# A change to a kernel

A Trainium2 kernel in raw Bass. Each change is traced through the code before it is run; then its result is given, and at the end why.

## The kernel

This version passes the check below. Parts that the changes do not touch are left out, as marked.

~~~python
import itertools
from contextlib import ExitStack
import concourse.bass as bass
from concourse import mybir
ALU = mybir.AluOpType
ACT = mybir.ActivationFunctionType
AX = mybir.AxisListType
F32 = mybir.dt.float32
F32R = mybir.dt.float32r
BF16 = mybir.dt.bfloat16
FP16 = mybir.dt.float16
I32 = mybir.dt.int32
U16 = mybir.dt.uint16
N = 1250
T = 125
NT = N // T
E = 40000
CH = 125
NCH = E // CH
CG = 4
REM_R = 4
LANES = 128
NRUN = NCH // CG
EQ = 4
EJ = NCH // EQ
R = 3
WD = 25
NW = N // WD
WT = T // WD
KEY = R * WD
BANK = NT // 2
MAGIC = 12582912.0
EXACT = 4096.0
WITHIN = "the kernel's own arithmetic keeps 0 <= lo < hi <= NRUN: hi = max(last + 1, 1), lo <= hi - 1"
H = 12
HH = H // 2
HD = 64
# ... lines 38 to 42 left out
NOEDGE = 1e30
A1_K = 2 * H
ROWS = [(0, 418), (418, 416), (834, 416)]
def count_matrices(nc, io, dram, csum, nbr, a1_high, a1_low, a2_col, a_rows, under, stored, proj_out, rows_out, ident):
    stage, csf, xs, xT, res, iota_key, row, rowp, num = under
    with ExitStack() as ctx:
        sb = lambda name, shape, dt: ctx.enter_context(nc.sbuf_tensor(name, shape, dt))
        ps = lambda name, shape, dt: ctx.enter_context(nc.psum_tensor(name, shape, dt))
        sem = lambda name: ctx.enter_context(nc.semaphore(name))
# ... lines 52 to 63 left out
        wst = sb("window_start", [NW, 2], F32)
        hit = sb("hits", [NW, 3, NRUN], F32)
        rng = sb("ranges", [NW, 4], F32)
# ... lines 67 to 84 left out
        row_in = sem("row_in"); rem_ready = sem("rem_ready"); consts = sem("consts"); dv = sem("dv")
        rng_ready = sem("rng_ready")
# ... lines 87 to 97 left out
        def tile_staged(eng, tt, b):
            eng.wait_ge(evac[0], (tt * WT + (3, WT)[b]) * 2)
            eng.wait_ge(evac[1], (tt * WT + (2, WT)[b]) * 2)
        def run_range(eng, w):
            both = nc.s_assert_within(eng.value_load(tab[0:1, bass.ds(w, 1)]), 0, NRUN * 128 + NRUN,
                                      skip_runtime_bounds_check_because=WITHIN)
            return (nc.s_assert_within(eng.snap(both >> 7), 0, NRUN - 1, skip_runtime_bounds_check_because=WITHIN),
                    nc.s_assert_within(eng.snap(both & 127), 1, NRUN, skip_runtime_bounds_check_because=WITHIN))
        block = ctx.enter_context(nc.Block())
        @block.sync
        def _(sp):
            for n, name in enumerate(("src", "dst", "edge_type_3")):
                sp.dma_start(raw[:, n], io[name].rearrange("(q j p) -> j q p", q=EQ, j=EJ)).then_inc(raw_in, 16)
            for b in range(2):
                sp.dma_start(wfc2[:, b], io["L0_gnn_W_fc"]).then_inc(w_in, 16)
                sp.dma_start(wres2[:, b], io["L0_gnn_W_res"]).then_inc(w_in, 16)
            sp.dma_start(attn[0:H, :], io["L0_gnn_attn_l"]).then_inc(w_in, 16)
            sp.dma_start(attn[H:2 * H, :], io["L0_gnn_attn_r"]).then_inc(w_in, 16)
            sp.dma_start(xs[:], io["x"][0:T, :]).then_inc(x_in, 16)
            sp.wait_ge(ends_ready, 2)
            with nc.allow_non_contiguous_dma(reason="640 numbers"):
                sp.dma_start(dram["ends"].rearrange("m (q j) -> j m q", q=EQ), ends[:]).then_inc(ends_out, 16)
            sp.wait_ge(ends_out, 16)
            for m in range(2):
                sp.dma_start(row[:, m], dram["ends"][m:m + 1, :].to_broadcast([NW, NCH])).then_inc(row_in, 16)
# ... lines 123 to 129 stand in the diff
                    sp.dma_start(xs[:], io["x"][bass.ds((g + 1) * T, T), :]).then_inc(x_in, 16)
                sp.wait_ge(proj_kept, g * 5 + 5)
                sp.dma_start(dram["res"][bass.ds(g * T, T), :], res[:].rearrange("p m f -> p (m f)")).then_inc(proj_out, 16)
# ... lines 133 to 149 stand in the diff
            counted = dict(allow_small_or_imprecise_dtypes=True)
            nc.gpsimd.memset(u[:], 0.0).then_inc(cleared, 1)
            nc.gpsimd.memset(wresT[:], 0.0).then_inc(cleared, 1)
            nc.gpsimd.iota(iota_rem[:], [[1, T], [0, CG]], channel_multiplier=0, **counted).then_inc(consts, 1)
            nc.gpsimd.iota(iota_key[:], [[R * N, NT], [N, R], [1, WD]], channel_multiplier=0, **counted).then_inc(consts, 1)
            nc.gpsimd.iota(minus_w[:], [[-WD, NW]], channel_multiplier=0, **counted).then_inc(consts, 1)
            nc.gpsimd.iota(num[:, 0], [[1, NRUN]], base=1, channel_multiplier=0, **counted).then_inc(consts, 1)
            nc.gpsimd.iota(num[:, 1], [[-1, NRUN]], base=NRUN, channel_multiplier=0, **counted).then_inc(consts, 1)
            nc.gpsimd.iota(wst[:], [[WD - 1, 2]], channel_multiplier=WD, **counted).then_inc(consts, 1)
            nc.gpsimd.memset(oh_rem[:, :, T + 1:LANES, :], 0.0).then_inc(consts, 1)
            nc.gpsimd.memset(oh_rem[:, :, T:T + 1, :], 1.0).then_inc(consts, 1)
            nc.gpsimd.memset(nob[:], NOEDGE).then_inc(consts, 1)
            nc.gpsimd.memset(zero[:], 0.0).then_inc(consts, 1)
            for g in range(NT):
                pool.wait_ge(proj_kept, 5 * g + 5)
                if g:
                    pool.wait_ge(rows_out, 32 * g)
# ... lines 167 to 170 left out
        def _(dve):
# ... lines 172 to 174 left out
            nc.vector.tensor_scalar(stile[:], flt[:, 0], float((1 - T) / 2), 1.0 / T, ALU.add, ALU.mult).then_inc(magic, 1)
# ... lines 176 to 180 left out
            nc.vector.scalar_tensor_tensor(out=rem[:], in0=stile[:], scalar=-float(T), in1=flt[:, 0],
                                           op0=ALU.mult, op1=ALU.add).then_inc(keyed, 1)
            nc.vector.scalar_tensor_tensor(out=key[:], in0=stile[:], scalar=float(R), in1=flt[:, 2],
                                           op0=ALU.mult, op1=ALU.add).then_inc(magic, 1)
            dve.wait_ge(magic, 4)
            nc.vector.scalar_tensor_tensor(out=key[:], in0=key[:], scalar=float(N), in1=flt[:, 1],
                                           op0=ALU.mult, op1=ALU.add).then_inc(keyed, 1)
            nc.vector.tensor_reduce(ends[:, 0], flt[:, 1], AX.X, ALU.min).then_inc(ends_ready, 1)
            nc.vector.tensor_reduce(ends[:, 1], flt[:, 1], AX.X, ALU.max).then_inc(ends_ready, 1)
# ... lines 190 to 204 left out
                dve.wait_ge(turned, m + 1)
                nc.vector.tensor_copy(edge[:, m], tp[0:CH, m, 0:NCH]).then_inc(edges_ready, 1)
# ... lines 207 to 241 stand in the diff
            dve.wait_ge(edges_ready, 2)
            items = [dve.alloc_register(f"items_dve{p}") for p in range(2)]
            for p in range(2):
                dve.reg_mov(items[p], 0)
            def one_hots(tt, i):
                w, p = tt * (2 * WT) + i, i % 2
                with dve.Fori(*run_range(dve, w)) as q:
                    n = dve.snap(items[p])
                    for b in range(CG):
                        dve.wait_ge(oh_used[p][b], n)
                        c = q * CG + b
                        nc.vector.tensor_scalar(oh_key[:, p, b], iota_key[:].rearrange("e s r d -> e (s r d)"),
                                                edge[:, 1, bass.ds(c, 1)], minus_w[:, bass.ds(w, 1)],
                                                ALU.subtract, ALU.is_equal).then_inc(oh_ready[p][b], 1)
                    dve.reg_add(items[p], items[p], 1)
            def add_counts(tt, b):
                tile_staged(dve, tt, b)
# ... lines 259 to 261 left out
                nc.vector.tensor_tensor(csf[:], stage[0:T, b, 0], stage[0:T, b, 1], ALU.add).then_inc(half, 1)
                dve.wait_ge(half, g + 1)
                nc.vector.tensor_tensor(csf[:], csf[:], stage[0:T, b, 2], ALU.add).then_inc(summed, 1)
            def tile(tt, b, before=None):
                for i in range(WT):
                    one_hots(tt, b * WT + i)
                    if i == 1 and before:
                        add_counts(*before)
# ... lines 270 to 292 left out
            def tile(tt, b):
                g = tt * 2 + b
                act.wait_ge(stored[b], tt * (16 * (R + 1)))
                if not (isinstance(g, int) and g == 0):
                    act.wait_ge(summed, g - 1)
                for i in range(WT):
                    w = b * WT + i
                    act.wait_ge(win_full[w % 2], tt * WT + w // 2 + 1)
                    for m in range(2):
                        nc.scalar.copy(
                            stage[:, b, :, m * BANK:(m + 1) * BANK, i * WD:(i + 1) * WD],
                            win[0:T + 1, w % 2, m, 0:BANK * KEY].rearrange("p (s r d) -> p r s d", s=BANK, r=R)
                        ).then_inc(evac[w % 2], 1)
                    if i == 0:
                        keep_turned(g)
                    if i == 2:
                        keep_products(g)
# ... lines 310 to 328 left out
        def _(pe):
            pe.wait_ge(keyed, 2)
            for m, ed in enumerate((rem[:], key[:])):
                for q in range(EQ):
                    ins = nc.tensor.transpose(tp[0:CH, m, q * EJ:(q + 1) * EJ], ed[:, q], ident[0:EJ, 0:EJ])
# ... lines 334 to 351 left out
            def window(tt, w):
# ... lines 353 to 358 left out
                with pe.Fori(lo, hi) as q:
                    n = pe.snap(items[p])
                    for b in range(CG):
                        pe.wait_ge(oh_ready[p][b], n + 1)
                        for m in range(2):
                            ins = nc.tensor.matmul(win[:, p, m, 0:BANK * KEY], oh_rem[:, bass.ds(q, 1), :, b].rearrange("e q s -> e (q s)"),
# ... lines 365 to 369 left out
            def turn_x(g):
# ... lines 371 to 374 left out
                for k in range(KX):
                    ins = nc.tensor.transpose(tp[:, k // 3, (k % 3) * T:(k % 3 + 1) * T],
# ... lines 377 to 383 left out
            def scores(g):
                for k in range(KX):
                    nc.tensor.matmul(sc[0:T, 0, 0:2 * H], xT[:, k // 3, k % 3], u[:, k], start=k == 0, stop=k == KX - 1)
                for k in range(KX):
                    ins = nc.tensor.matmul(sc[0:H, 1, 0:T], u[:, k, 0:H], xT[:, k // 3, k % 3],
                                           start=k == 0, stop=k == KX - 1)
                ins.then_inc(proj_done, 1)
            def turn_sum(tt, b, last=False):
# ... lines 392 to 395 left out
                for s in range(NT):
                    ins = nc.tensor.transpose(tp[0:T, s // 4, (s % 4) * T:(s % 4 + 1) * T], csf[:, s],
                                              ident[0:T, 0:T])
                ins.then_inc(turned_c, 1)
            def tile(tt, b):
                g = tt * 2 + b
                for i in range(WT):
                    window(tt, b * WT + i)
                    if i == 0:
                        turn_x(g)
                    if i == 1:
                        residual(g)
                        scores(g)
# ... lines 409 to 417 left out
def identity(nc, ident):
    with nc.semaphore("id_zero") as id_zero, nc.semaphore("id_done") as id_done, nc.Block() as block:
        @block.gpsimd
        def _(pool):
            nc.gpsimd.memset(ident[:], 0.0).then_inc(id_zero, 1)
            pool.wait_ge(id_zero, 1)
            nc.gpsimd.affine_select(out=ident[:], in_=ident[:], compare_op=ALU.not_equal, fill=1.0, base=0,
# ... lines 425 to 435 stand in the diff
    with ExitStack() as ctx:
        sb = lambda name, shape, dt: ctx.enter_context(nc.sbuf_tensor(name, shape, dt))
        ps = lambda name, shape, dt: ctx.enter_context(nc.psum_tensor(name, shape, dt))
        sem = lambda name: ctx.enter_context(nc.semaphore(name))
        pw = sb("pw", [T, 3, N], F32)
        lowb = sb("low_spread", [T, 2, N], F32)
        junk = sb("junk", [T, 2, N], BF16)
        wfc = sb("wfc", [HD, HD], F32)
        wfcT = sb("wfcT", [HD + 1, HD + 1], F32)
        tops = sb("tops", [T, NU], F32)
        steps = sb("bias_steps", [T, 7, NT], F32)
        lows_of = sb("low_cols", [T, 2, 3, NT], F32)
        pick = sb("pick_rows", [128, H + 1], F32R)
        row = sb("low_rows", [3 * NT, T], F32)
        den = sb("den", [T, 2, NT // 2], F32)
        rden = sb("rden", [T, 2, NT // 2], F32)
        nt = sb("nt", [T, NT], I32)
        ntf = sb("ntf", [T, NT], F32)
        over = nbr.rearrange("p t n -> p (t n)").bitcast(F32)
        kind = over[:, 0:NT * 96].rearrange("p (t k) -> p t k", t=NT)
# ... lines 456 to 464 stand in the diff
        pc = ps("head_sums", [128, 3 * 512], F32)
        po = pc[0:HD + 1]
        pd = pc[:, 0:512]
        turned_low = pc[0:3 * NT, N:N + T]
        turned_emb = spreads[:, 384:384 + R]
        sums = spreads[0:T, 0:1024].rearrange("p (m c) -> p m c", m=2)[:, :, 0:NT // 2 * (HD + 1)].rearrange(
            "p m (t f) -> p m t f", f=HD + 1)
        small_in = sem("small_in"); picked = sem("picked"); deg_in = sem("deg_in"); emb_turned = sem("emb_turned"); emb_kept = sem("emb_kept"); wfc_in = sem("wfc_in"); x_in = [sem(f"x_in{b}") for b in range(2)]
        res_in = sem("res_in")
        low_out = sem("low_out"); low_in = [sem(f"low_in{b}") for b in range(2)]
        r1_in = [sem(f"r1_in{b}") for b in range(2)]; r1_set = sem("r1_set"); widened = sem("widened"); zed = sem("zed")
# ... lines 476 to 482 stand in the diff
        o_kept = sem("o_kept"); o_turned = sem("o_turned"); denned = sem("denned"); shared = sem("shared")
        res_added = sem("res_added")
        block = ctx.enter_context(nc.Block())
        @block.sync
        def _(sp):
            def load_x(h):
                if h >= 2:
                    sp.wait_ge(x_in[h % 2], 16 * (h // 2))
                sp.dma_start(x[:, :, h, 0:HD], io["x"][:, h * HD:(h + 1) * HD].rearrange("(t p) f -> p t f", p=T)
                             ).then_inc(x_in[h % 2], 16)
            def spread_low(h):
                sp.wait_ge(low_kept, h + 1)
                sp.dma_start(dram["low"][h].rearrange("m (t p) -> (m t) p", p=T), row[:]).then_inc(low_out, 16)
# ... lines 496 to 498 left out
                sp.dma_start(a_rows[rows_of(h), :], dram["low"][h, 0:2]).then_inc(r1_in[h % 2], 16)
                if h >= 2:
                    sp.wait_ge(zed, (h - 1) * NT)
# ... lines 502 to 527 stand in the diff
        def _(pool):
            counted = dict(allow_small_or_imprecise_dtypes=True)
            nc.gpsimd.tensor_tensor(pick[0:A1_K, 0:H], ident[0:A1_K, 0:H], ident[0:A1_K, H:2 * H], ALU.add).then_inc(picked, 1)
            nc.gpsimd.tensor_scalar(pick[0:66, H:H + 1], ident[0:66, 0:1], 0.0, 1.0, ALU.mult, ALU.add).then_inc(picked, 1)
# ... lines 532 to 535 left out
            def lows(h):
                a2, at, n = a2_col[:, :, h], [steps[:, j] for j in range(7)], h * 8
                pool.wait_ge(maxed, (h + 1) * NT)
                pool.wait_ge(low_ready, 3 * h)
                nc.gpsimd.tensor_tensor(at[0], tops[:, h * NT:(h + 1) * NT], a2, ALU.add).then_inc(bias_step, 1)
                nc.gpsimd.tensor_scalar(at[5], a2, SLOPE, None, ALU.mult).then_inc(bias_step, 1)
                pool.wait_ge(bias_step, n + 1)
                nc.gpsimd.tensor_scalar(at[1], at[0], 0.0, 1.0 - SLOPE, ALU.max, ALU.mult).then_inc(bias_step, 1)
                nc.gpsimd.tensor_scalar(at[2], at[0], SLOPE, None, ALU.mult).then_inc(bias_step, 1)
                pool.wait_ge(bias_step, n + 4)
                nc.gpsimd.tensor_tensor(at[3], at[1], at[2], ALU.add).then_inc(bias_step, 1)
                nc.gpsimd.tensor_scalar(at[4], at[0], -GONE, None, ALU.is_gt).then_inc(bias_step, 1)
                pool.wait_ge(bias_step, n + 6)
                nc.gpsimd.tensor_tensor(at[3], at[3], at[4], ALU.mult).then_inc(bias_step, 1)
# ... lines 550 to 556 left out
                nc.gpsimd.tensor_copy(high.bitcast(F32R), at[6]).then_inc(low_ready, 1)
                pool.wait_ge(low_ready, 3 * h + 2)
# ... lines 559 to 571 stand in the diff
                    pool.wait_ge(res_in, 16)
                at = res[:, :, h * HD:(h + 1) * HD]
                nc.gpsimd.tensor_tensor(at, share.rearrange("p m t f -> p (m t) f"), at, ALU.add).then_inc(res_added, 1)
            def kinds_and_zeros():
                pool.wait_ge(maxed, NU)
# ... lines 577 to 581 left out
                nc.gpsimd.memset(emb_cols[:], 0.0).then_inc(kinds, 1)
                pool.wait_ge(kinds, 4)
                nc.gpsimd.memset(hot_rows[64:TY].bitcast(F32), 0.0).then_inc(kinds, 1)
# ... lines 585 to 587 left out
            for u in range(NU):
# ... lines 589 to 592 left out
                if s == 3 and h >= 2:
                    add(h - 2)
                if s == 5 and h == H - 2:
                    kinds_and_zeros()
            add(H - 2)
            add(H - 1)
        @block.scalar
        def _(act):
# ... lines 601 to 611 stand in the diff
                nc.scalar.copy(row[:], turned_low).then_inc(low_kept, 1)
            def keep_sums(h):
                act.wait_ge(summed, (h + 1) * NT)
# ... lines 615 to 626 stand in the diff
                h, s = divmod(u, NT)
                if u + 1 < NU:
                    bend(u + 1)
                exponent(u)
                if s == 2 and h:
                    keep_sums(h - 1)
                    if h + 1 < H:
                        keep_low(h + 1)
            keep_sums(H - 1)
        @block.vector
# ... lines 637 to 655 stand in the diff
                nc.vector.tensor_copy(ntf[:], nt[:]).then_inc(dc, 1)
                nc.vector.tensor_copy(kinds_at, kinds_at.bitcast(I32)).then_inc(dc, 1)
                dve.wait_ge(dc, 4)
                nc.vector.tensor_tensor(hot[:], kind[:, :, 0:TY],
                                        ntf[:, :, None].to_broadcast([T, NT, TY]), ALU.is_equal)
                nc.vector.tensor_scalar(hot_rows[0:64], kinds_at, kind_col[:], None, ALU.is_equal)
            def emb_columns():
                dve.wait_ge(emb_turned, 1)
                for c in range(3):
                    nc.vector.tensor_copy(emb_cols[:, c * 32:c * 32 + R], turned_emb).then_inc(emb_kept, 1)
            def best(u):
                h, t = divmod(u, NT)
# ... lines 668 to 685 stand in the diff
                nc.vector.tensor_scalar(den[:], sums[:, :, :, HD], 1e-30, None, ALU.max).then_inc(denned, 1)
                dve.wait_ge(denned, 2 * h + 1)
                nc.vector.reciprocal(rden[:], den[:]).then_inc(denned, 1)
                dve.wait_ge(denned, 2 * h + 2)
                dve.wait_ge(res_added, h)
                nc.vector.tensor_tensor(share, sums[:, :, :, 0:HD],
                                        rden[:, :, :, None].to_broadcast([T, 2, NT // 2, HD]), ALU.mult).then_inc(shared, 1)
            for t in range(NT):
                best(t)
# ... lines 695 to 730 stand in the diff
                    ins = nc.tensor.matmul(r1[:, o:o + w], pick[at, H:H + 1].to_broadcast([2, T]),
                                           a_rows[at, o:o + w].bitcast(F32R), start=True, stop=True)
                ins.then_inc(r1_set, 1)
            def turn_low(h):
                pe.wait_ge(low_ready, 3 * h + 3)
                pe.wait_ge(low_kept, h)
                nc.tensor.transpose(turned_low, lows_of[:, h % 2].rearrange("p m t -> p (m t)"), ident[0:T, 0:T]).then_inc(low_turned, 1)
            def gather(u):
                h, s = divmod(u, NT)
                pe.wait_ge(weighed, u + 1)
                if s == 0:
                    pe.wait_ge(x_in[h % 2], 16 * (h // 2 + 1))
                    if h == 0:
                        pe.wait_ge(ones, 1)
                    pe.wait_ge(o_kept, h)
# ... lines 746 to 752 stand in the diff
            def turn_sums(h):
                pe.wait_ge(o_kept, h + 1)
                pe.wait_ge(maxed, min(h + 4, H) * NT)
                pe.wait_ge(shared, h)
                for t in range(NT):
                    ins = nc.tensor.matmul(sums[:, t // 5, t % 5], oT[:, t], wfcT[:], start=True, stop=True)
                ins.then_inc(o_turned, 1)
            pe.wait_ge(picked, 2)
            pe.wait_ge(rows_out, 32 * NT)
            spread(0)
            pe.wait_ge(wfc_in, 16)
# ... lines 764 to 771 stand in the diff
            for u in range(NU):
                h, s = divmod(u, NT)
# ... lines 774 to 782 left out
                if h == H - 1 and s == 3:
                    pe.wait_ge(small_in, 48)
                    pe.wait_ge(shared, H - 2)
                    nc.tensor.transpose(turned_emb, emb, ident[0:R, 0:R]).then_inc(emb_turned, 1)
# ... lines 787 to 790 left out
WIDE = max(w for _, w in ROWS)
TY = 64 + R
WS = 3
PA = 7
# ... lines 795 to 804 left out
STEPS = []
# ... lines 806 to 825 left out
LAST = STEPS[-1]
# ... lines 827 to 837 left out
def rgcn_layers(nc, io, dram, out, ident, accT, back, emb_w, g_hi, g_lo, gs, bias, hot, hot_rows, emb_cols, many,
# ... lines 839 to 841 left out
    with ExitStack() as ctx:
        sem = lambda name: ctx.enter_context(nc.semaphore(name))
        sb = lambda name, shape: ctx.enter_context(nc.sbuf_tensor(name, shape, F32))
        pb = ctx.enter_context(nc.psum_tensor("banks", [128, 8, 512], F32))
# ... lines 846 to 931 left out
        def _(pe):
            def aggregate(s, exact):
# ... lines 934 to 946 left out
                for j, (a, b) in enumerate(pairs):
                    if not exact:
                        a, b = f32(a), f32(b)
                    ins = nc.tensor.matmul(pb[0:rows, PA, 0:s.w], a, b, start=j == 0, stop=j == len(pairs) - 1)
                ins.then_inc(agg_done, 1)
            def product(s, between):
# ... lines 953 to 958 left out
                for m in range(s.mt):
# ... lines 960 to 975 left out
                    for j, (a, b) in enumerate(parts):
                        ins = nc.tensor.matmul(pb[:, m, 0:s.w], a, b, start=s.first and j == 0,
                                               stop=s.last and j == len(parts) - 1)
                ins.then_inc(prod_done, 1)
            def embed():
                pe.wait_ge(emb_in, 16 * (R + 1))
                half = D1 // 2
                for q in range(R + 1):
                    for c in range(2):
                        ins = nc.tensor.matmul(pb[0:TY, 2 * q + c, 0:half], emb_cols[:],
                                               emb_raw[:, q, c * half:(c + 1) * half], start=True, stop=True)
                ins.then_inc(emb_done, 1)
            def turn_x1(t, c):
# ... lines 989 to 995 left out
                for j in range(3):
                    ins = nc.tensor.transpose(pb[:, bank, j * T:(j + 1) * T], x1[t % 3][:, (3 * c + j) * 128:(3 * c + j + 1) * 128],
                                              ident[0:T, 0:T])
                ins.then_inc(xt_turned, 1)
            def turn_h(n, t):
                kt = STEPS[HEADS_OF[n]].kt
                for c in range(2):
# ... lines 1003 to 1007 left out
                    for j, k in enumerate(range(4 * c, min(kt, 4 * c + 4))):
                        ins = nc.tensor.transpose(pb[0:T, 6 + c, j * 128:(j + 1) * 128], accT[:, k, t * T:(t + 1) * T], ident[:])
                    ins.then_inc(h_turned, 1)
            def turn_back(c, half):
# ... lines 1012 to 1023 left out
                for j in range(3):
                    k = 3 * half + j
                    ins = nc.tensor.transpose(pb[0:w, bank, j * 128:(j + 1) * 128], accT[:, k, o:o + w], ident[:])
                ins.then_inc(back_turned, 1)
            def program(exact):
# ... lines 1029 to 1032 left out
                for s in STEPS:
                    more = STEPS[s.i + 1] if s is not LAST else None
# ... lines 1035 to 1156 left out
        def _(dve):
# ... lines 1158 to 1198 left out
            def scale(s):
# ... lines 1200 to 1292 left out
def build(nc, io, out):
    dram = {name: nc.dram_tensor("s_" + name, list(shape), F32, kind="Internal").ap() for name, shape in {
        "ends": (2, NCH), "ct": (R, N, N), "deg": (NT, R * NT * T), "x1": (N, D), "inv": (R, N),
        "res": (N, D), "low": (H, 3, N)}.items()}
    sb = nc.sbuf_tensor
    with ExitStack() as ctx:
        t = lambda name, shape, dt=F32: ctx.enter_context(sb(name, shape, dt))
        ident = t("ident", [128, 128])
        identity(nc, ident)
        with (sb("ct_stage", [T + 1, 2, R, NT, T], F32) as stage, sb("csum_f", [T, NT, T], F32) as csf, sb("x_tile", [T, D], F32) as xs,
# ... lines 1303 to 1305 left out
            under = stage, csf, xs, xT, res_tile, iota_key, row, rowp, num
        with sb("csum", [128, NT * N], F32) as c, sb("nbr", [128, NT * N], BF16) as m:
            csum, nbr = (a[0:T].rearrange("p (t n) -> p t n", t=NT) for a in (c, m))
# ... lines 1309 to 1313 left out
        hot = t("hot", [T, NT, TY], F32R)
        hot_rows = t("hot_rows", [TY, N], F32R)
        emb_cols = t("emb_cols", [128, TY])
        g_lo = t("g_lo", [128, 2, WIDE], F32R)
        gs = t("gs", [128, WIDE])
        inv = t("inv", [128, 2, WIDE])
        with sb("x1_tiles", [T, 2, D], F32) as x1_tiles, sb("bias_cols", [128, 3, KH], F32) as bias:
            pass
        a1_high = t("a1_high", [T, NT, H])
        a1_low = t("a1_low", [T, NT, H])
        a2_col = t("a2_col", [T, NT, H])
        a_rows = t("a_rows", [66, N])
        many = t("many", [1, 1], I32)
        stored = [ctx.enter_context(nc.semaphore(f"stored{b}")) for b in range(2)]
        proj_out = ctx.enter_context(nc.semaphore("proj_out"))
        rows_out = ctx.enter_context(nc.semaphore("rows_out"))
        with sb("under_y", [128, 26070], F32), sb("y", [T, YS, N], F32) as y:
            csum16 = y[:].rearrange("p u n -> p (u n)").bitcast(U16).rearrange("p (t n) -> p t n", t=NT)
        count_matrices(nc, io, dram, csum16, nbr, a1_high, a1_low, a2_col, a_rows, under, stored, proj_out, rows_out, ident)
        with sb("x", [T, NT, D1], F32) as x_place:
            share = x_place[:, :, D1 - HD:D1].rearrange("p (m t) f -> p m t f", m=2)
            x = x_place[:, :, 0:H * (HD + 1)].rearrange("p t (h f) -> p t h f", f=HD + 1)
        h_hi = t("h_hi", [T, NT, D1], F32R)
        with sb("res", [T, NT, D1], F32) as res_place:
# ... lines 1338 to 1344 stand in the diff
        ct1 = t("ct_in1", [T, NT, WIDE], F32R)
        rgcn_layers(nc, io, dram, out, ident, accT, back, emb_w, t("g_hi", [128, 2, WIDE], F32R), g_lo, gs, bias,
                    hot, hot_rows, emb_cols, many, x, res, h_hi, h_lo, (ct0, ct1), emb_raw,
                    w_hi, t("w_lo", [128, WS, D1], F32R), t("w_raw", [128, 2, D1]),
                    inv, x1_tiles)
# ... lines 1350 to 1352 left out
def kernel(**inputs):
# ... lines 1354 to 1358 left out
    io = {n: nc.dram_tensor(f"in_{n}_dram", arrays[f"in_{n}_dram"].shape,
                            mybir.dt.from_np(arrays[f"in_{n}_dram"].dtype), kind="ExternalInput").ap() for n in _INS}
    out = nc.dram_tensor("out_0_dram", (N, D), F32, kind="ExternalOutput").ap()
    build(nc, io, out)
    return run_bass_kernel_spmd(nc, [arrays], core_ids=[0]).results[0]["out_0_dram"]
~~~

## The check

Each version is built for the chip and then run in the instruction-level simulator with its race detector on. The run must end, and the outputs must be finite and agree with the reference within bounds. A version can fail by a data race, a semaphore race, a deadlock, NaN or inf, wrong values, a read of memory that it has not written, or a refusal by the build. The simulator fills memory that was never written with NaN and refuses most reads of bytes that still belong to an earlier tile.

## Change 1, to the kernel above

~~~diff
--- before.py
+++ after.py
@@ -123,7 +123,7 @@
             sp.wait_ge(rng_ready, 1)
             with nc.allow_non_contiguous_dma(reason="100 numbers"):
                 sp.dma_start(tabf[:], rng[:, 2:3]).then_inc(tab_in, 16)
-            def tile(tt, b, more=True):
+            def tile(tt, b, more=True, kept=0):
                 g = tt * 2 + b
                 if more:
                     sp.wait_ge(xt_turned, g + 1)
@@ -133,17 +133,19 @@
                 sp.wait_ge(rows_split, g * 2 + 2)
                 for m in range(2):
                     sp.dma_start(a_rows[m * H:(m + 1) * H, bass.ds(g * T, T)], splitrow[:, m]).then_inc(rows_out, 16)
-                tile_staged(sp, tt, b)
-                for r in range(R):
+                if kept < R:
+                    tile_staged(sp, tt, b)
+                for r in range(R - kept):
                     sp.dma_start(dram["ct"][r].rearrange("(s p) (u c d) -> p s u c d", p=T, c=2, d=T)[:, :, bass.ds(tt, 1), b].rearrange(
                         "p s u d -> p s (u d)"), stage[0:T, b, r]).then_inc(stored[b], 16)
-                sp.dma_start(dram["deg"][bass.ds(g, 1), :],
-                             stage[T:T + 1, b].rearrange("a r s d -> a (r s d)")).then_inc(stored[b], 16)
+                if not kept:
+                    sp.dma_start(dram["deg"][bass.ds(g, 1), :],
+                                 stage[T:T + 1, b].rearrange("a r s d -> a (r s d)")).then_inc(stored[b], 16)
             with sp.Fori(0, NT // 2 - 1) as tt:
                 tile(tt, 0)
                 tile(tt, 1)
-            tile(NT // 2 - 1, 0)
-            tile(NT // 2 - 1, 1, False)
+            tile(NT // 2 - 1, 0, kept=2)
+            tile(NT // 2 - 1, 1, more=False, kept=3)
             sp.wait_ge(rows_out, 32 * NT)
         @block.gpsimd
         def _(pool):
@@ -207,35 +209,38 @@
             nc.vector.tensor_copy(rem16[:], tp[0:CH, 0, 0:NCH]).then_inc(edges_ready, 1)
             dve.wait_ge(edges_ready, 3)
             dve.wait_ge(consts, 10)
+            def ranges():
+                dve.wait_ge(row_in, 32)
+                dve.wait_ge(consts, 10)
+                for m, op in enumerate((ALU.min, ALU.max)):
+                    nc.vector.tensor_reduce(rowp[:, m], row[:, m].rearrange("w (i c) -> w i c", c=CG), AX.X,
+                                            op).then_inc(dv, 1)
+                dve.wait_ge(dv, 2)
+                nc.vector.tensor_scalar(hit[:, 0], rowp[:, 0], wst[:, 1:2], None, ALU.is_le).then_inc(dv, 1)
+                dve.wait_ge(dv, 3)
+                nc.vector.scalar_tensor_tensor(out=hit[:, 0], in0=rowp[:, 1], scalar=wst[:, 0:1], in1=hit[:, 0],
+                                               op0=ALU.is_ge, op1=ALU.mult).then_inc(dv, 1)
+                dve.wait_ge(dv, 4)
+                for m in range(2):
+                    nc.vector.tensor_tensor(hit[:, 1 + m], hit[:, 0], num[:, m], ALU.mult).then_inc(dv, 1)
+                dve.wait_ge(dv, 6)
+                for m in range(2):
+                    nc.vector.tensor_reduce(rng[:, 2 + m:3 + m], hit[:, 1 + m], AX.X, ALU.max).then_inc(dv, 1)
+                dve.wait_ge(dv, 8)
+                nc.vector.tensor_scalar(rng[:, 1:2], rng[:, 2:3], 1.0, None, ALU.max).then_inc(dv, 1)
+                nc.vector.tensor_scalar(rng[:, 0:1], rng[:, 3:4], -1.0, float(NRUN), ALU.mult, ALU.add).then_inc(dv, 1)
+                dve.wait_ge(dv, 10)
+                nc.vector.scalar_tensor_tensor(out=rng[:, 0:1], in0=rng[:, 1:2], scalar=-1.0, in1=rng[:, 0:1],
+                                               op0=ALU.add, op1=ALU.min).then_inc(dv, 1)
+                dve.wait_ge(dv, 11)
+                nc.vector.scalar_tensor_tensor(out=rng[:, 2:3], in0=rng[:, 0:1], scalar=128.0, in1=rng[:, 1:2],
+                                               op0=ALU.mult, op1=ALU.add).then_inc(rng_ready, 1)
             for i in range(0, NRUN, REM_R):
                 nc.vector.tensor_tensor(oh_rem[:, i:i + REM_R, 0:T, :], iota_rem[:, None].to_broadcast([CH, REM_R, T, CG]),
                                         rem16[:, i * CG:(i + REM_R) * CG].rearrange("e (q c) -> e q c", c=CG)[:, :, None]
                                         .to_broadcast([CH, REM_R, T, CG]), ALU.is_equal).then_inc(rem_ready, 1)
-            dve.wait_ge(row_in, 32)
-            dve.wait_ge(consts, 10)
-            for m, op in enumerate((ALU.min, ALU.max)):
-                nc.vector.tensor_reduce(rowp[:, m], row[:, m].rearrange("w (i c) -> w i c", c=CG), AX.X,
-                                        op).then_inc(dv, 1)
-            dve.wait_ge(dv, 2)
-            nc.vector.tensor_scalar(hit[:, 0], rowp[:, 0], wst[:, 1:2], None, ALU.is_le).then_inc(dv, 1)
-            dve.wait_ge(dv, 3)
-            nc.vector.scalar_tensor_tensor(out=hit[:, 0], in0=rowp[:, 1], scalar=wst[:, 0:1], in1=hit[:, 0],
-                                           op0=ALU.is_ge, op1=ALU.mult).then_inc(dv, 1)
-            dve.wait_ge(dv, 4)
-            for m in range(2):
-                nc.vector.tensor_tensor(hit[:, 1 + m], hit[:, 0], num[:, m], ALU.mult).then_inc(dv, 1)
-            dve.wait_ge(dv, 6)
-            for m in range(2):
-                nc.vector.tensor_reduce(rng[:, 2 + m:3 + m], hit[:, 1 + m], AX.X, ALU.max).then_inc(dv, 1)
-            dve.wait_ge(dv, 8)
-            nc.vector.tensor_scalar(rng[:, 1:2], rng[:, 2:3], 1.0, None, ALU.max).then_inc(dv, 1)
-            nc.vector.tensor_scalar(rng[:, 0:1], rng[:, 3:4], -1.0, float(NRUN), ALU.mult, ALU.add).then_inc(dv, 1)
-            dve.wait_ge(dv, 10)
-            nc.vector.scalar_tensor_tensor(out=rng[:, 0:1], in0=rng[:, 1:2], scalar=-1.0, in1=rng[:, 0:1],
-                                           op0=ALU.add, op1=ALU.min).then_inc(dv, 1)
-            dve.wait_ge(dv, 11)
-            nc.vector.scalar_tensor_tensor(out=rng[:, 2:3], in0=rng[:, 0:1], scalar=128.0, in1=rng[:, 1:2],
-                                           op0=ALU.mult, op1=ALU.add).then_inc(rng_ready, 1)
+                if i == NRUN // 2:
+                    ranges()
             dve.wait_ge(tab_in, 16)
             nc.vector.tensor_copy(tab[:], tabf[:]).then_inc(tab_ready, 1)
             dve.wait_ge(tab_ready, 1)
@@ -425,11 +430,13 @@
                                     pattern=[[-1, 128]], channel_multiplier=1).then_inc(id_done, 1)
 NU = H * NT
 YS = 5
+Y_AT = [(u + 3) % YS for u in range(NU)]
+WIDENED = [6, 7, 8, 9, 0, 1, 2, 3, 4, 5]
 GONE = 1e25
 MAXIMA = [(), (), (0,), (1,), (2,), (3,), (4, 5), (6,), (7,), (8, 9)]
 SPANS = [(0, 512), (512, 512), (1024, N - 1024)]
 R1_SPANS = [(286, 512), (798, N - 798), (0, 286)]
-def attention(nc, io, dram, x, res, share, oT, cols, csum, csum16, nbr, y, stored, proj_out, rows_out, node, ident):
+def attention(nc, io, dram, stage, x, res, share, oT, cols, csum, csum16, nbr, y, stored, proj_out, rows_out, node, ident):
     a1_high, a1_low, a2_col, a_rows = cols
     rows_of = lambda h: slice(32 + 32 * (h % 2), 34 + 32 * (h % 2))
     hot, hot_rows, emb_cols, many = node
@@ -456,9 +463,10 @@
         kinds_at = over[0:64, NT * 96:NT * 96 + N]
         kind_col = sb("kind_col", [64, 1], F32)
         emb = lowb[0:R, 0, 0:128]
-        part = pw[0:NT * R, 2].rearrange("q (s d) -> q s d", s=NT)
-        deg = pw[0:NT * R, 1, 0:T]
+        part = junk[0:NT * R].rearrange("q b n -> q (b n)").bitcast(F32).rearrange("q (s d) -> q s d", s=NT)
+        deg = sb("degrees", [NT * R, T], F32)
         top_col = sb("top_col", [NT * R, 1], F32)
+        top_row = sb("top_row", [1, NT * R], F32)
         top = sb("top", [1, 1], F32)
         spreads = ps("spreads", [128, 5 * 512], F32)
         a1, r1 = spreads[0:T, 0:N], spreads[0:T, N:2 * N]
@@ -476,7 +484,7 @@
         kinds = sem("kinds"); ones = sem("x_ones"); a1_set = sem("a1_set")
         wfc_kept = sem("wfc_kept"); wfc_clear = sem("wfc_clear")
         dc = sem("dv_c0"); inv_ready = sem("inv_ready"); inv_out = sem("inv_out"); deg_turned = sem("deg_turned")
-        most_in = sem("most_in"); nodes_read = sem("nodes_read")
+        most_in = sem("most_in"); top_in = sem("top_in"); nodes_read = sem("nodes_read")
         maxed = sem("maxed"); bias_step = sem("bias_step"); low_ready = sem("low_ready"); low_turned = sem("low_turned")
         low_kept = sem("low_kept")
         bent = sem("bent"); raised = sem("raised"); weighed = sem("weighed"); summed = sem("summed_e")
@@ -502,26 +510,35 @@
                 sp.dma_start(lowb[:, h % 2], dram["low"][h, 2:3].to_broadcast([T, N])).then_inc(low_in[h % 2], 16)
             sp.dma_start(wfc[:], io["L0_gnn_W_fc"]).then_inc(wfc_in, 16)
             load_x(0)
-            for b in range(2):
-                sp.wait_ge(stored[b], 16 * (R + 1) * (NT // 2))
-            sp.wait_ge(proj_out, 16 * NT)
-            sp.dma_start(part, dram["deg"].rearrange("t (r s d) -> (t r) s d", r=R, s=NT)).then_inc(deg_in, 16)
+            for b, kept in ((0, 2), (1, 3)):
+                g = NT - 2 + b
+                for r in range(R - kept, R):
+                    sp.dma_start(dram["ct"][r].rearrange("(s p) d -> p s d", p=T)[:, :, g * T:(g + 1) * T],
+                                 stage[0:T, b, r]).then_inc(stored[b], 16)
+                sp.dma_start(dram["deg"][g:g + 1, :], stage[T:T + 1, b].rearrange("a r s d -> a (r s d)")).then_inc(stored[b], 16)
             with nc.allow_non_contiguous_dma(reason="1250 numbers"):
                 sp.dma_start(nt[:], io["node_type_3"].rearrange("(t p) -> p t", p=T)).then_inc(small_in, 16)
             load_x(1)
             spread_low(0)
-            sp.wait_ge(inv_ready, 1)
-            for t in range(NT):
-                sp.dma_start(dram["inv"][:, t * T:(t + 1) * T], deg[t * R:(t + 1) * R, :]).then_inc(inv_out, 16)
             spread_low(1)
+            sp.wait_ge(proj_out, 16 * NT)
             sp.dma_start(res, dram["res"].rearrange("(t p) f -> p t f", p=T)).then_inc(res_in, 16)
             for h in range(2, H):
                 load_x(h)
                 spread_low(h)
             sp.wait_ge(maxed, NU)
+            for b in range(2):
+                sp.wait_ge(stored[b], 16 * (R + 1) * (NT // 2))
+            sp.dma_start(part, dram["deg"].rearrange("t (r s d) -> (t r) s d", r=R, s=NT)).then_inc(deg_in, 16)
             sp.dma_start(kinds_at.bitcast(I32), io["node_type_3"].rearrange("(a n) -> a n", a=1).to_broadcast([64, N])).then_inc(small_in, 16)
             sp.wait_ge(zed, (H - 1) * NT)
             sp.dma_start(emb, io["L1_gnn_node_emb"]).then_inc(small_in, 16)
+            sp.wait_ge(inv_ready, 1)
+            for t in range(NT):
+                sp.dma_start(dram["inv"][:, t * T:(t + 1) * T], deg[t * R:(t + 1) * R, :]).then_inc(inv_out, 16)
+            sp.wait_ge(most_in, 1)
+            with nc.allow_non_contiguous_dma(reason="30 numbers"):
+                sp.dma_start(top_row[:], top_col[:]).then_inc(top_in, 16)
             sp.wait_ge(inv_out, 16 * NT)
             sp.wait_ge(res_in, 16)
         @block.gpsimd
@@ -559,13 +576,11 @@
                 nc.gpsimd.tensor_tensor(lows_of[:, h % 2, 1], at[6], high, ALU.subtract).then_inc(low_ready, 1)
             def weights(u):
                 pool.wait_ge(raised, u + 1)
-                if u == 0:
-                    pool.wait_ge(nodes_read, 2)
-                if u == 1:
-                    pool.wait_ge(inv_out, 16 * NT)
+                if u < NT:
+                    pool.wait_ge(widened, WIDENED.index(u) + 1)
                 if u >= 3:
                     pool.wait_ge(summed, u - 2)
-                nc.gpsimd.tensor_tensor(pw[:, u % 3], y[:, u % YS], csum[:, u % NT], ALU.mult).then_inc(weighed, 1)
+                nc.gpsimd.tensor_tensor(pw[:, u % 3], y[:, Y_AT[u]], csum[:, u % NT], ALU.mult).then_inc(weighed, 1)
             def add(h):
                 pool.wait_ge(shared, h + 1)
                 if h == 0:
@@ -601,11 +616,11 @@
             def bend(u):
                 h, s = divmod(u, NT)
                 act.wait_ge(zed, u + 1)
-                nc.scalar.activation(y[:, u % YS], y[:, u % YS], ACT.Relu, scale=-1.0,
+                nc.scalar.activation(y[:, Y_AT[u]], y[:, Y_AT[u]], ACT.Relu, scale=-1.0,
                                      bias=a1_low[:, s, h:h + 1]).then_inc(bent, 1)
             def exponent(u):
                 act.wait_ge(bent, u + 1)
-                nc.scalar.activation(y[:, u % YS], y[:, u % YS], ACT.Exp, scale=-1.0).then_inc(raised, 1)
+                nc.scalar.activation(y[:, Y_AT[u]], y[:, Y_AT[u]], ACT.Exp, scale=-1.0).then_inc(raised, 1)
             def keep_low(h):
                 act.wait_ge(low_turned, h + 1)
                 act.wait_ge(low_out, 16 * h)
@@ -615,12 +630,14 @@
                 act.wait_ge(low_turned, min(h + 3, H))
                 act.wait_ge(o_turned, h)
                 nc.scalar.copy(oT, po[:, 0:N].rearrange("p (t n) -> p t n", t=NT)).then_inc(o_kept, 1)
-            for b in range(2):
-                act.wait_ge(stored[b], 16 * (R + 1) * (NT // 2))
             act.wait_ge(proj_out, 16 * NT)
-            for t in range(NT):
+            for t in WIDENED:
+                if t == 0:
+                    act.wait_ge(stored[0], 16 * (R + 1) * (NT // 2))
+                if t == 3:
+                    act.wait_ge(stored[1], 16 * (R + 1) * (NT // 2))
+                    keep_low(0)
                 nc.scalar.copy(csum[:, t], csum16[:, t]).then_inc(widened, 1)
-            keep_low(0)
             keep_low(1)
             bend(0)
             for u in range(NU):
@@ -637,19 +654,22 @@
         def _(dve):
             def degrees():
                 dve.wait_ge(deg_in, 16)
-                nc.vector.tensor_reduce(deg, part.rearrange("q s d -> q d s"), AX.X, ALU.add).then_inc(dc, 1)
+                nc.vector.tensor_reduce(deg[:], part.rearrange("q s d -> q d s"), AX.X, ALU.add).then_inc(dc, 1)
                 dve.wait_ge(dc, 1)
-                nc.vector.tensor_reduce(top_col[:], deg, AX.X, ALU.max).then_inc(most_in, 1)
-                nc.vector.tensor_scalar(deg, deg, 1.0, None, ALU.max).then_inc(dc, 1)
+                nc.vector.tensor_reduce(top_col[:], deg[:], AX.X, ALU.max).then_inc(most_in, 1)
+                nc.vector.tensor_scalar(deg[:], deg[:], 1.0, None, ALU.max).then_inc(dc, 1)
                 dve.wait_ge(dc, 2)
-                nc.vector.reciprocal(deg, deg).then_inc(inv_ready, 1)
-                dve.wait_ge(deg_turned, 2)
-                nc.vector.tensor_reduce(top[:], pd[0:1, 0:NT * R], AX.X, ALU.max).then_inc(nodes_read, 1)
+                nc.vector.reciprocal(deg[:], deg[:]).then_inc(inv_ready, 1)
+            def most():
+                dve.wait_ge(top_in, 16)
+                nc.vector.tensor_reduce(top[:], top_row[:], AX.X, ALU.max).then_inc(nodes_read, 1)
+                dve.wait_ge(nodes_read, 1)
+                nc.vector.tensor_scalar(many[:], top[:], EXACT, None, ALU.is_gt).then_inc(nodes_read, 1)
+            def weight_turned():
+                dve.wait_ge(deg_turned, 1)
                 dve.wait_ge(wfc_clear, 1)
                 nc.vector.tensor_copy(wfcT[0:HD, 0:HD], pd[0:HD, 128:128 + HD]).then_inc(wfc_kept, 1)
                 nc.vector.memset(wfcT[HD:HD + 1, HD:HD + 1], 1.0).then_inc(wfc_kept, 1)
-                dve.wait_ge(nodes_read, 1)
-                nc.vector.tensor_scalar(many[:], top[:], EXACT, None, ALU.is_gt).then_inc(nodes_read, 1)
             def kind_tables():
                 dve.wait_ge(small_in, 48)
                 dve.wait_ge(kinds, 5)
@@ -668,18 +688,18 @@
                 dve.wait_ge(a1_set, h + 1)
                 if u >= 2:
                     dve.wait_ge(maxed, u - 1)
-                nc.vector.tensor_tensor_reduce(junk[:, u % 2], a1[:, 0:N], nbr[:, t], 1.0, -NOEDGE / 10,
+                nc.vector.tensor_tensor_reduce(junk[:, u % 2], a1 if h else r1, nbr[:, t], 1.0, -NOEDGE / 10,
                                                ALU.subtract, ALU.max, tops[:, u:u + 1]).then_inc(maxed, 1)
             def bend_low(u):
                 h, s = divmod(u, NT)
                 dve.wait_ge(r1_set, h + 1)
                 if s == 0:
                     dve.wait_ge(low_in[h % 2], 16 * (h // 2 + 1))
-                if u == 0:
-                    dve.wait_ge(widened, NT)
+                if u < YS:
+                    dve.wait_ge(widened, 2 * u + 2)
                 if u >= YS:
                     dve.wait_ge(weighed, u - YS + 1)
-                nc.vector.scalar_tensor_tensor(out=y[:, u % YS], in0=r1, scalar=a1_high[:, s, h:h + 1],
+                nc.vector.scalar_tensor_tensor(out=y[:, Y_AT[u]], in0=r1, scalar=a1_high[:, s, h:h + 1],
                                                in1=lowb[:, h % 2], op0=ALU.add, op1=ALU.max).then_inc(zed, 1)
             def divide(h):
                 dve.wait_ge(o_turned, h + 1)
@@ -695,36 +715,44 @@
             for t in range(NT):
                 best(NT + t)
                 if t == NT // 2:
-                    degrees()
+                    weight_turned()
             for h in range(H):
                 for s in range(NT):
                     bend_low(h * NT + s)
                     if h >= 2 and s == 1:
                         divide(h - 2)
+                    if h == H - 1 and s == 3:
+                        degrees()
                     if h + 2 < H:
                         for t in MAXIMA[s]:
                             best((h + 2) * NT + t)
             kind_tables()
             emb_columns()
+            most()
             divide(H - 2)
             divide(H - 1)
         @block.tensor
         def _(pe):
             def spread(h):
-                if h:
+                to = a1 if h else r1
+                if h >= 2:
                     pe.wait_ge(maxed, h * NT)
-                for i, (o, w) in enumerate(SPANS):
+                for i, (o, w) in enumerate(SPANS if h else R1_SPANS):
+                    if h == 1 and i == 2:
+                        pe.wait_ge(maxed, NT)
                     if h >= 2 and i == 2:
                         pe.wait_ge(zed, (h - 2) * NT + 3)
                     if h >= 4 and i == 0:
                         pe.wait_ge(shared, h - 3)
-                    ins = nc.tensor.matmul(a1[:, o:o + w], pick[0:A1_K, h:h + 1].to_broadcast([A1_K, T]),
+                    ins = nc.tensor.matmul(to[:, o:o + w], pick[0:A1_K, h:h + 1].to_broadcast([A1_K, T]),
                                            a_rows[0:A1_K, o:o + w].bitcast(F32R), start=True, stop=True)
                 ins.then_inc(a1_set, 1)
             def spread_r1(h):
                 at = rows_of(h)
                 pe.wait_ge(r1_in[h % 2], 16 * (h // 2 + 1))
                 pe.wait_ge(zed, h * NT)
+                if h == 0:
+                    pe.wait_ge(maxed, NT)
                 for o, w in R1_SPANS:
                     if o == 0:
                         pe.wait_ge(maxed, min(h + 2, H) * NT)
@@ -746,7 +774,6 @@
                     pe.wait_ge(low_kept, min(h + 2, H))
                     if h == 0:
                         pe.wait_ge(wfc_kept, 2)
-                        pe.wait_ge(nodes_read, 1)
                 for o, w in SPANS:
                     ins = nc.tensor.matmul(po[:, o:o + w], x[:, s, h], pw[:, u % 3, o:o + w], start=s == 0, stop=s == NT - 1)
                 ins.then_inc(summed, 1)
@@ -764,8 +791,6 @@
             nc.tensor.transpose(pd[0:HD, 128:128 + HD], wfc[:], ident[0:HD, 0:HD]).then_inc(deg_turned, 1)
             spread(1)
             turn_low(0)
-            pe.wait_ge(most_in, 1)
-            nc.tensor.transpose(pd[0:1, 0:NT * R], top_col[:], ident[0:NT * R, 0:NT * R]).then_inc(deg_turned, 1)
             spread_r1(0)
             turn_low(1)
             spread(2)
@@ -1338,7 +1363,7 @@
             res = res_place[:, :, 0:D]
             oT = res_place[0:HD + 1, :, D:D + T]
         h_lo = t("h_lo", [T, NT, D1], F32R)
-        attention(nc, io, dram, x, res, share, oT, (a1_high, a1_low, a2_col, a_rows), csum, csum16, nbr, y, stored, proj_out, rows_out, (hot, hot_rows, emb_cols, many), ident)
+        attention(nc, io, dram, under[0], x, res, share, oT, (a1_high, a1_low, a2_col, a_rows), csum, csum16, nbr, y, stored, proj_out, rows_out, (hot, hot_rows, emb_cols, many), ident)
         ct0 = t("ct_in0", [T, NT, WIDE], F32R)
         with sb("emb_raw", [128, R + 1, D1], F32) as emb_raw:
             pass
~~~

### Trace

1. Hunks in order.
 - `count_matrices`, SP: `tile` gains `kept`; the last two tiles omit `ct` stores, `deg` stores and (b=1) `tile_staged`. Touches `stage`, `stored`.
 - DVE: the `rng` chain becomes `ranges()`, called inside the `oh_rem` loop at `i == NRUN // 2`.
 - Constants `Y_AT`, `WIDENED`; `attention` takes `stage`.
 - `part` moves to `junk`, `deg` gets its own tensor, `top_row` and `top_in` are new.
 - SP: deferred stores first, `deg` load late, `inv` and `top_row` DMAs at the end.
 - Pool: `widened` waits replace `nodes_read` and `inv_out`; y slots use `Y_AT`.
 - ACT: widening order, `stored` waits inside it, `keep_low(0)` before t=3.
 - DVE: `degrees` split into `degrees`, `most`, `weight_turned`; head 0 maxima read `r1`; `bend_low` waits change.
 - PE: `spread(0)` writes `r1`; the `top_col` transpose and the `nodes_read` wait go.

2. Does every `stored` wait still get its full count? stored[0]: tt=0..3 give 4 × 64 = 256, and ACT's count-phase wait at tt=4 is `tt * (16 * (R + 1))` = 256. The last tile in that phase has `range(R - kept)` = range(1), +16. Attention adds r=1,2 (+32) and deg (+16): 320. stored[1]: 256, then nothing, then three ct and one deg: 320. `16 * (R + 1) * (NT // 2)` = 320. Each wait for 320 needs every increment, so no subset can meet it.

3. Do deferred stores hit the right DRAM? Old view: column (u c d) with u=4, c=b, so offset (8+b)·125. New: g = 8+b, `g * T:(g + 1) * T`. The shape [125,10,125] matches `stage[0:T, b, r]`. The deg row g also matches.

4. Is `stage` still intact when attention reads it? It is 2·3·10·125·4 = 30000 B per partition, first after `ident`. `csum` is allocated at the same place once that scope closes, 5000 B per t. Half b=0 is bytes 0..14999 = csum t 0,1,2; half b=1 is t 3,4,5. ACT widens 6,7,8,9 first (30000 upward), waits stored[0]=320 before t=0 and stored[1]=320 before t=3. Bytes above 30000 held the other under-tensors; the only outgoing DMA among the printed ones, from `res`, is covered by `act.wait_ge(proj_out, 16 * NT)`. No byte is overwritten before its store lands.

5. Who orders ACT's last copies into `stage` before SP's deferred reads, now that `tile_staged` is skipped? The reads sit in a later `nc.Block()`. `ident` is written by Pool in one block and used by PE in the next after only `pe.wait_ge(keyed, 2)`, so the kernel relies on block ends ordering engine work. DVE's `add_counts` also waits for the evacuations before the block can close. The Trainium skill does not say what a block end does; the printed use of `ident` needs exactly this ordering in the passing version.

6. `csum16` shares bytes with `y`: 2500 B per t, so slot k holds t=2k, 2k+1. Y_AT: u=0→3 (t 6,7), wait widened 2; u=1→4 (8,9), 4; u=2→0 (0,1), 6; u=3→1 (2,3), 8; u=4→2 (4,5), 10. All five agree with `2 * u + 2` and `WIDENED`. For u=5 the slot is 3 again, with wait weighed 1 from u=0; u=119 uses slot 2, last held by u=114, wait weighed 115. Pool's read of csum[u]: u=0 waits 5, the place of t=0; u=5 waits 10; u=6 waits 1. ACT is strict FIFO, so the counts identify the copies.

7. `ranges()` placement: NRUN=80, the loop steps 4, and i=40 is reached. It waits row_in 32, which needs SP after `ends_ready` 2, incremented earlier on DVE. The dv chain is verbatim, total 11. `rem_ready` still gets 20 increments in order. No cycle.

8. PSUM for head 0. `r1` is spreads columns 1250..2499. R1_SPANS land at 1536 (bank 3), 2048..2499 (bank 4), 1250..1535 (bank 2); none crosses a bank. `spread(1)` writes banks 0 and 1 at once while DVE reads banks 2-4. Its third span, 1024..1249, is bank 2 and waits `maxed, NT`. `spread_r1(0)` waits `maxed, NT` before banks 3,4, while best(10..19) reads a1 in banks 0-2; for `o == 0` it waits maxed 20. `spread(2)` waits maxed 20, and its bank 2 span waits zed 3, when DVE next needs best(20), which needs a1_set 3. No collision opens. start=True flags clear only bits, and no group is open there.

9. Start-up cycle? SP issues wfc, x, deferred stores, nt, x(1), then waits low_kept 1. ACT needs stored (already issued), then `keep_low(0)` needs low_turned 1: PE needs low_ready 3, from Pool after maxed 10, from DVE after a1_set 1, from PE's first spread. PE's spread(1) wants maxed 10 only. `weight_turned` needs deg_turned 1, issued before spread(1); wfc_clear's writer is in left-out lines and its wait is not new. keep_low(1) needs low_out 16 from spread_low(0). DVE bend_low(0) needs r1_set 1, which needs maxed 20 and r1_in. All reachable.

10. wfc transpose: pc bank 0, read by DVE; meanwhile PE writes turned_low at columns 1250.. (bank 2). gather(0) waits wfc_kept 2 before po. Removing nodes_read leaves no reader of pd unguarded, since the top transpose is gone.

11. Late degrees. SP waits maxed 120 and stored 320, then writes `part` in `junk`: 2·1250·2 B = 1250 fp32 = 10·125. All `junk` writers finished by maxed 120. Could DVE hang in `degrees()` at h=11, s=3? maxed 120 comes from h=9; SP first passes spread_low(11): zed 100 and low_kept 12, the latter given by ACT at h=10, s=2. Nothing needs DVE past u=113. Closed.

12. Tail: `inv_ready` precedes the inv DMAs from private `deg`; most_in precedes the top_row DMA. Its shapes [1,30] and [30,1] have the form of `tabf[:], rng[:, 2:3]`, since `tab` is indexed [0:1, w]. `most()` waits top_in 16, reduces, waits nodes_read 1, writes `many`. PE's emb transpose needs small_in 48: SP's emb DMA waits zed 110, before inv_ready. dc counts: reduce 1, max 2, ntf 3, kinds 4, against the wait for 4. inv_out 160 is awaited at SP's end, ahead of the later layers.

13. `res` load: proj_out 160 now stands directly before it. pw no longer holds part or deg, so Pool's dropped waits guarded nothing remaining.

14. Space: growth is 500 + 120 B per partition before padding; the total cannot be formed from the printed lines.

15. Weighing: counts, byte halves, slots and banks all match exactly. The riskiest new access is the deferred read of `stage` under `csum`, closed by `act.wait_ge(stored[0], ...)` at t=0 and `stored[1]` at t=3, plus the block end. Residual doubt is space and the left-out lines. The forecast is a pass.

Verdict before the run: it passes the check (chance of passing: 85 in 100).

### Result

The version failed with a data race.

~~~text
RaceCondition: Single-core race (core 0)
WRITE(degrees) without proper synchronization with prior op WRITE(y) which is Activation instruction #456, but this WRITE is only synchronized with Activation instructions through #451.
Prior Instruction I-4602 : ACT Activation wait:S[zed]>=113 out=[dt.float32@y_set:[[6250, 125], [1, 1250]]] in=[dt.float32@y_set:[[6250, 125], [1, 1250]], dt.float32@a1_low_set+35:[[120, 125], [1, 1]], -1, 0] func=ActivationFunctionType.Relu  update:S[bent]++1
Current Instruction I-5432 : DVE TensorReduce wait:S[deg_in]>=16 out=[dt.float32@degrees_set:[[125, 30], [1, 125]]] in=[dt.float32@junk_set:[[1250, 30], [1, 125], [125, 10]]] op=AluOpType.add axis=AxisListType.X  update:S[dv_c0]++1
~~~

## Trying a fix

The message says DVE's first `tensor_reduce` in `degrees()` writes bytes of `y` that ACT's `bend(112)` wrote. Its `zed` count 113 gives u = 112, whose slot is (112 + 3) % 5 = 0, the start of `y`. `y` sits above the 26070-word reservation `under_y`, and attention's tensors must end below it. The change adds 500 B in `deg = sb("degrees", ...)` and 120 B in `top_row`, likely past that end. A wait for the write of `bend(112)` alone is no cure: `bend_low(117)` writes slot 0 again, while the `inv` DMAs need `degrees`. This repair takes bytes outside `y`. Row 0 of `lowb` is dead after u = 109, and `emb` takes only its columns 0 to 127. `degrees` can take 128 to 252 and `top_row` 256 to 285, with a wait for `zed` 110; enlarging `under_y` would instead raise the space total.

~~~diff
--- before.py
+++ after.py
@@ -465,7 +465,7 @@
         emb = lowb[0:R, 0, 0:128]
         part = junk[0:NT * R].rearrange("q b n -> q (b n)").bitcast(F32).rearrange("q (s d) -> q s d", s=NT)
-        deg = sb("degrees", [NT * R, T], F32)
+        deg = lowb[0:NT * R, 0, 128:128 + T]
         top_col = sb("top_col", [NT * R, 1], F32)
-        top_row = sb("top_row", [1, NT * R], F32)
+        top_row = lowb[0:1, 0, 256:256 + NT * R]
         top = sb("top", [1, 1], F32)
         spreads = ps("spreads", [128, 5 * 512], F32)
@@ -655,4 +655,5 @@
             def degrees():
                 dve.wait_ge(deg_in, 16)
+                dve.wait_ge(zed, (H - 1) * NT)
                 nc.vector.tensor_reduce(deg[:], part.rearrange("q s d -> q d s"), AX.X, ALU.add).then_inc(dc, 1)
                 dve.wait_ge(dc, 1)
~~~

Both additions leave the allocator, so the 620 B of growth are gone and neither tensor can reach `y`. Head 11 reads `lowb` row 1, so row 0 is free. The new wait for 110 cannot block: DVE has issued `bend_low(113)` before it. SP already waits for `zed` 110 before `emb` and then `top_row`. The column ranges are disjoint. The remaining risk is a later fault that this early stop hid, in the tail or the later layers. Chance of passing: 85 in 100.

The patched version passed the check.

The pass bears out that moving both tensors off the new allocations removes the race; it was not run on a chip. It cures the fault and keeps the late degree work. "likely past that end" rests on no full sum of the printed tensors. No run tested the wait for `zed` 110 alone. `top_col` and `top` still stand below `y`, and no printed line enforces that limit.

## Why change 1 failed

`y` is a view whose scope closes at once, so later allocations must stay inside the pad's 104280 B while `y` is in use, and no printed line enforces it. Before the change `part` and `deg` lay in `pw`, so only `top_col` and `top` followed `kind_col`. The message shows `degrees` written over bytes of slot 0, so the bytes are truly shared and a chip could be harmed: the rewrite of slot 0 may come before the `inv` DMAs read.

The trace in hindsight. Step 14 went wrong: "the total cannot be formed from the printed lines." The limit that matters is printed, the 26070-float pad under `y`. `h_hi` and `h_lo` stand in it, and the slice `D:D + T` in `oT`, with D at least 12·64 = 768, gives D1 ≥ 893. They take at least 71440 B and leave at most 32840 B. Attention's tensors up to `kind_col` take 32232 B unpadded; `degrees`, `top_col`, `top_row` and `top` bring that to 32860 B. That `degrees` itself reaches slot 0 needs a larger D1 or padding, neither printed.

Step 12 repeated the assumption with "private `deg`". Step 6 followed `y` only against `csum16` and never asked what is allocated below its start. Step 11 checked that `degrees()` cannot hang, but not which bytes it writes. Step 15 named space as a doubt yet ranked it below the `stage` read. The counts in steps 2, 6 and 8 recount correctly.

To carry over. When a change adds a tensor to a kernel that keeps views of closed allocations behind a hand-sized pad, add up the bytes up to that pad's end, bounding unprinted dimensions by the slices taken of them.
